# A change to a kernel

A Trainium2 kernel in Tile for eight cores. Each change is traced through the code before it is run; then its result is given, and at the end why.

## The inputs

From the reference program:

~~~python
kernel_name = 'mk_seq_preln_d1_jaxref_r8_197ccc'
~~~

The reference program's inputs, by name, type and shape, before any split over the cores:

~~~text
L0_attn_x: bfloat16 [4, 1024, 128]
L0_attn_Wq: bfloat16 [128, 512]
L0_attn_Wkv: bfloat16 [128, 1024]
L0_attn_Wout: bfloat16 [512, 128]
L0_attn_lambda_q1: bfloat16 [32]
L0_attn_lambda_k1: bfloat16 [32]
L0_attn_lambda_q2: bfloat16 [32]
L0_attn_lambda_k2: bfloat16 [32]
L0_attn_gamma: bfloat16 [64]
L0_ffn_sim_matrix: bfloat16 [128, 16]
L0_ffn_gates: bfloat16 [16]
L0_ffn_q_proj: bfloat16 [16, 128, 64]
L0_ffn_k_proj: bfloat16 [16, 128, 64]
L0_ffn_v_proj: bfloat16 [16, 128, 64]
L0_ffn_o_proj: bfloat16 [16, 64, 128]
~~~

## The kernel

This version passes the check below. Lines that stand in the diff are not repeated here, as marked.

~~~python
import math
from collections import deque
from contextlib import ExitStack
import numpy as np
import concourse.bass as bass
import concourse.tile as tile
from concourse import mybir
from concourse.libnrt import (
    PhysicalAddress,
    get_dma_mask_from_physical,
    logical_to_physical_core_id,
)
F32 = mybir.dt.float32
BF = mybir.dt.bfloat16
AF = mybir.ActivationFunctionType
OP = mybir.AluOpType
LAMBDA_INIT = 0.8 - 0.6 * math.exp(-0.3 * 1)
NPASS = 4
NEG = -1e30
BIG = 1e30
def input_shard_spec():
    return {}
def _phys(arm, rank):
    first = arm.logical - arm.logical % 8
    return logical_to_physical_core_id(first + rank, arm.node_id_4, trn_type="TRN2")
def kernel(tc, ins, outs):
    nc = tc.nc
    out = outs[0]
    x = ins["L0_attn_x"]
    with ExitStack() as es:
        const = es.enter_context(tc.sbuf_pool(name="const", bufs=1))
        work = es.enter_context(tc.sbuf_pool(name="work", bufs=2))
        ppool = es.enter_context(tc.sbuf_pool(name="ppool", bufs=4))
        psS = es.enter_context(tc.psum_pool(name="psS", bufs=3))
        psA = es.enter_context(tc.psum_pool(name="psA", bufs=1))
# ... lines 36 to 43 stand in the diff
        x5 = x.rearrange("b (i p two) c -> b two p i c", i=4, two=2, p=128)
        xq = const.tile([128, 4, 128], BF, name="xq")
        xo = const.tile([128, 4, 128], BF, name="xo")
        src = x5[bass.ds(bidx, 1), bass.ds(par, 1)].rearrange("b t p i c -> (b t p) i c")
        nc.sync.dma_start(out=xq[:], in_=src)
        src = x5[bass.ds(bidx, 1), bass.ds(1 - par, 1)].rearrange("b t p i c -> (b t p) i c")
        nc.sync.dma_start(out=xo[:], in_=src)
        wq = const.tile([128, 512], BF, name="wq")
        wkv = const.tile([128, 1024], BF, name="wkv")
        nc.scalar.dma_start(out=wq[:], in_=ins["L0_attn_Wq"][:, :])
        nc.scalar.dma_start(out=wkv[:], in_=ins["L0_attn_Wkv"][:, :])
        ptab = nc.inline_tensor(
            np.stack([np.full((128,), NEG, np.float32), np.zeros((128,), np.float32)]),
            name="ptab",
        )
        pb32 = const.tile([128, 128], F32, name="pb32")
        nc.sync.dma_start(
            out=pb32[:], in_=ptab[bass.ds(par, 1), :].rearrange("a c -> (a c)").partition_broadcast(128)
        )
        lamv = const.tile([128, 4, 32], BF, name="lamv")
        for i, n in enumerate(["q1", "k1", "q2", "k2"]):
            nc.sync.dma_start(
                out=lamv[:, i, :], in_=ins["L0_attn_lambda_" + n][:].partition_broadcast(128)
            )
        gcol = const.tile([128, 1], BF, name="gcol")
        for i in range(2):
            nc.sync.dma_start(
                out=gcol[64 * i : 64 * i + 64, :], in_=ins["L0_attn_gamma"][:].unsqueeze(1)
            )
        wout = const.tile([128, 4, 128], BF, name="wout")
        nc.sync.dma_start(
            out=wout[:], in_=ins["L0_attn_Wout"].rearrange("(a p) c -> p a c", p=128)
        )
        simt = const.tile([128, 16], BF, name="simt")
        nc.sync.dma_start(out=simt[:], in_=ins["L0_ffn_sim_matrix"][:, :])
        gat = const.tile([128, 16], BF, name="gat")
        nc.sync.dma_start(out=gat[:], in_=ins["L0_ffn_gates"][:].partition_broadcast(128))
        wqk2 = const.tile([128, 16, 2, 64], BF, name="wqk2")
        wv2 = const.tile([128, 16, 64], BF, name="wv2")
        wo2 = const.tile([128, 8, 128], BF, name="wo2")
        nc.sync.dma_start(out=wqk2[:, :, 0, :], in_=ins["L0_ffn_q_proj"].rearrange("e c d -> c e d"))
        nc.sync.dma_start(out=wqk2[:, :, 1, :], in_=ins["L0_ffn_k_proj"].rearrange("e c d -> c e d"))
        nc.sync.dma_start(out=wv2[:], in_=ins["L0_ffn_v_proj"].rearrange("e c d -> c e d"))
        nc.sync.dma_start(
            out=wo2[:],
# ... lines 89 to 126 stand in the diff
                pattern=[[-2, 8], [-1, 2], [0, 64]], channel_multiplier=1,
            )
# ... lines 129 to 203 stand in the diff
            S = sbank([128, 2, 512], F32, "S")
            Ss[n, j] = S
            for kk in range(4):
                for b in range(2):
                    rows = slice(64 * b, 64 * b + 64)
                    nc.tensor.matmul(
                        S[:, b, kk * 128 : kk * 128 + 128], KT[c][rows, 4 * g + kk, :],
                        QT[p][rows, j, c, :], start=True, stop=True, skip_group_check=True,
                    )
        def ex(n, j):
            P = ppool.tile([128, 2, 4, 128], BF, name="P")
            Ps[n, j] = P
            S = Ss.pop((n, j))
            nc.scalar.activation(
                P[:].rearrange("p b m q -> p b (m q)"), S[:], AF.Exp, scale=32.0 ** -0.5
            )
# ... lines 220 to 247 stand in the diff
                replica_groups=groups,
                shared_outs=[t[:] for t in gath] + [t[:] for t in kvr],
                sems=2 * NPASS,
            )
        )
        def arms():
            return tc.SwitchCoreId([mybir.EngineType.Pool], n=256)
        def send(dst_ap, src_ap, arm, rank, sem):
            ph = _phys(arm, rank)
            pa = PhysicalAddress.from_phys(ph)
            mask = get_dma_mask_from_physical(arm.pa.phys, ph)
            cc.remote_dma(
                dst_ap, src_ap, remote_sem=sem, pid=pa.pnc, routing_id=arm.pa.rid,
                dma_engine_mask=mask,
            )
        def n_engines(arm, src_rank, dst_rank):
            return bin(get_dma_mask_from_physical(_phys(arm, src_rank), _phys(arm, dst_rank))).count("1")
        nlam = const.tile([128, 1], F32, name="nlam")
        woutg = const.tile([128, 4, 128], BF, name="woutg")
        simn = const.tile([128, 16], BF, name="simn")
        sig = const.tile([128, 16], F32, name="sig")
        parb = const.tile([128, 128], BF, name="parb")
        def derived():
            lprod = const.tile([128, 2, 32], F32, name="lprod")
            nc.vector.tensor_tensor(lprod[:, 0, :], lamv[:, 0, :], lamv[:, 1, :], OP.mult)
            nc.vector.tensor_tensor(lprod[:, 1, :], lamv[:, 2, :], lamv[:, 3, :], OP.mult)
# ... lines 274 to 281 stand in the diff
            nc.vector.tensor_scalar(gsc[:], gcol[:], 1.0 - LAMBDA_INIT, None, op0=OP.mult)
# ... lines 283 to 315 stand in the diff
            eng = nc.vector if tail else nc.gpsimd
            O1 = A[:, h0 : h0 + G, 0, 0:64]
            O2 = A[:, h0 : h0 + G, 1, 0:64]
            r = work.tile([128, G, 2], F32, name=f"r{G}")
            nc.vector.reciprocal(r[:], A[:, h0 : h0 + G, :, 64])
            nc.vector.tensor_scalar(r[:, :, 1], r[:, :, 1], nlam[:], None, op0=OP.mult)
            att = work.tile([128, G, 64], F32, name=f"att{G}")
# ... lines 323 to 345 stand in the diff
                return sbank(shape, dt, name) if tail else mbank(shape, dt, name)
            an = attn_n[p % 2][:].rearrange("p h d -> p (h d)")
            x1 = work.tile([128, 128], F32, name="x1")
            tp = bank([128, 4, 128], BF, "atp")
            for ch in range(4):
# ... lines 351 to 357 stand in the diff
            nc.vector.tensor_tensor(x1[:], op[:], xq[:, p, :], OP.add)
            st = work.tile([128, 6], F32, name="st2")
            nc.vector.bn_stats(out=st[:], in_=x1[:])
            mv = work.tile([128, 2], F32, name="mv2")
# ... lines 362 to 383 stand in the diff
            nc.vector.memset(L[:, 16:24], NEG)
            nc.vector.scalar_tensor_tensor(
                L[:, 0:16], lg[:], rs[:, 1:2], sig[:], op0=OP.mult, op1=OP.subtract
            )
            mx = work.tile([128, 8], F32, name="mx")
            nc.vector.max(out=mx[:], in_=L[:, 0:16])
            ia = work.tile([128, 2], F32, name="ia")
            nc.vector.tensor_scalar(ia[:, 0:1], mx[:, 0:1], 0.0, None, op0=OP.is_le)
            nc.vector.tensor_scalar(ia[:, 1:2], mx[:, 0:1], 0.0, None, op0=OP.max)
            w = work.tile([128, 16], F32, name="w")
# ... lines 394 to 400 stand in the diff
            rp = work.tile([128, 24], F32, name="rp")
            nc.vector.match_replace(
                out=rp[:], in_to_replace=tk[:], in_values=L[:], imm_value=BIG
            )
            mk = work.tile([128, 16], F32, name="mk")
            nc.vector.tensor_scalar(
                mk[:], rp[:, 0:16], BIG, ia[:, 0:1], op0=OP.is_equal, op1=OP.mult
            )
# ... lines 409 to 415 stand in the diff
            )
# ... lines 417 to 428 stand in the diff
                for e0 in range(0, 16, 4):
                    ps = bank([128, 4, 128], F32, "rwb")
                    for e in range(4):
                        nc.tensor.matmul(ps[:, e, :], sel[:, e0 + e, :], rwT[:], start=True, stop=True)
                    nc.vector.tensor_tensor(
                        hsT[:, e0 : e0 + 4, :], ps[:],
                        h2T[:].unsqueeze(1).to_broadcast([128, 4, 128]), OP.mult,
                    )
                for e0 in range(0, 8, 4):
                    ps = bank([128, 4, 128], F32, "rwb")
                    for e in range(4):
                        nc.tensor.matmul(
                            ps[:, e, :], sel2[:, e0 + e, :, :].rearrange("p a d -> p (a d)"), rwT[:],
                            start=True, stop=True,
                        )
                    nc.scalar.copy(rwb2[:, e0 : e0 + 4, :], ps[:])
            else:
                nc.sync.dma_start(out=rwd[p][:, :], in_=rwT[:])
                rwb = work.tile([128, 16, 128], BF, name="rwbS")
                nc.sync.dma_start(
                    out=rwb[:].rearrange("p e t -> p (e t)"),
                    in_=rwd[p][:, :].rearrange("e t -> (e t)").partition_broadcast(128),
                )
                rv = rwd[p][:, :].rearrange("(j two) t -> two j t", two=2)
                for k in range(2):
# ... lines 454 to 479 stand in the diff
            nc.vector.tensor_copy(
                kv[p][:, 0:128].rearrange("p (a d) -> p a d", a=2),
                kq[:, 128:192].unsqueeze(1).to_broadcast([128, 2, 64]),
            )
            nc.vector.tensor_copy(q2T[:], kq[:, 0:128])
# ... lines 485 to 497 stand in the diff
            bi = 0
# ... lines 499 to 505 stand in the diff
                        S2[:, k * 128 : k * 128 + 128], s_[j][:, 128:256], q2T[:],
                        start=True, stop=True, skip_group_check=True,
                    )
                    if diag:
                        nc.tensor.matmul(
                            S2[:, k * 128 : k * 128 + 128], ident[:],
                            (trib if s_ is kv else parb)[:], start=False, stop=True,
                            skip_group_check=True,
                        )
                nc.scalar.activation(
                    P2[:, bi : bi + len(ch), :].rearrange("p a q -> p (a q)"),
# ... lines 517 to 523 stand in the diff
                    pv[:, 0:128], s_[j][:, 0:128], P2[:, bi, :],
                    start=(bi == 0), stop=(bi == nb_ - 1), skip_group_check=True,
                )
                nc.tensor.matmul(
                    pv[:, 128:129], P2[:, bi, :], ones[:, 0:1],
                    start=False, stop=(bi == nb_ - 1), skip_group_check=True,
                )
            rl = work.tile([128, 1], F32, name="rl")
            pvb = work.tile([128, 128], BF, name="pvb")
            nc.vector.tensor_copy(pvb[:], pv[:, 0:128])
            nc.vector.reciprocal(rl[:], pv[:, 128:129])
            mxT = work.tile([128, 8, 128], BF, name="mxT")
            for e0 in range(0, 8, 4):
                nc.vector.tensor_tensor(
# ... lines 538 to 544 stand in the diff
                    o2[:], mxT[:, j, :], wo2[:, j, :], start=(j == 0), stop=(j == 7)
                )
            ob = gath[p][:, 0, :]
            nc.vector.scalar_tensor_tensor(ob, o2[:], rl[:], x1[:], op0=OP.mult, op1=OP.add)
            for arm in arms():
                me = arm.logical % 8
                if me != 0:
                    send(gath[p][:, me, :], ob, arm, 0, cc.sems[NPASS + p])
                else:
                    cc.wait_inc(
                        cc.sems[NPASS + p], sum(n_engines(arm, s, 0) for s in range(1, 8)),
                        acquire=[gath[p][:]],
                    )
            ov = out.rearrange("b (i p two) c -> i p b (two c)", i=4, two=2, p=128)
# ... lines 559 to 623 stand in the diff
~~~

## The check

Each version is built for the chip and then run in the instruction-level simulator with its race detector on. The run must end, and the outputs must be finite and agree with the reference within bounds. A version can fail by a data race, a semaphore race, a deadlock, NaN or inf, wrong values, a read of memory that it has not written, or a refusal by the build. The simulator fills memory that was never written with NaN and refuses most reads of bytes that still belong to an earlier tile. Tile gives a tile its slot at its first write; tiles of one tag take their slots in the order in which the code first writes them, while other ready work may be reordered; a deadlock over slots is found when the kernel is built.

## Change 1, to the kernel above

~~~diff
--- before.py
+++ after.py
@@ -36,8 +36,20 @@
         psM = es.enter_context(tc.psum_pool(name="psM", bufs=1))
         def sbank(shape, dt, name):
             return psS.tile(shape, dt, name=name, tag="S")
+        mtile = psM.tile([128, 512], F32, name="mtile")
+        mturn = [0]
         def mbank(shape, dt, name):
-            return psM.tile(shape, dt, name=name, tag="m")
+            n = 1
+            for d in shape[1:]:
+                n *= d
+            mturn[0] ^= 1
+            v = mtile[0 : shape[0], 256 * mturn[0] : 256 * mturn[0] + 256]
+            if dt != F32:
+                v = v.bitcast(dt)
+            v = v[:, 0:n]
+            if len(shape) == 3:
+                v = v.rearrange("p (a b) -> p a b", a=shape[1])
+            return v
         pid = nc.sync.partition_id()
         bidx = pid // 2
         par = pid % 2
@@ -89,38 +101,46 @@
             in_=ins["L0_ffn_o_proj"].rearrange("e d c -> (e d) c").rearrange("(j p) c -> p j c", p=128),
         )
         ident = const.tile([128, 128], BF, name="ident")
-        nc.vector.memset(ident[:], 0.0)
-        nc.gpsimd.affine_select(
-            out=ident[:], in_=ident[:], compare_op=OP.not_equal, fill=1.0, base=0,
-            pattern=[[-1, 128]], channel_multiplier=1,
-        )
         phalf = const.tile([128, 16], F32, name="phalf")
-        nc.vector.memset(phalf[:], 0.5)
         nhalf = const.tile([128, 16], F32, name="nhalf")
-        nc.vector.memset(nhalf[:], -0.5)
+        pexp = const.tile([128, 2], F32, name="pexp")
         warm = const.tile([128, 1], F32, name="warm")
-        nc.scalar.activation(warm[:], phalf[:, 0:1], AF.Exp)
         ones = const.tile([128, 128], BF, name="ones")
-        nc.vector.memset(ones[:], 1.0)
+        hmask = const.tile([128, 2], F32, name="hmask")
         V = const.tile([128, 8, 8, 65], BF, name="V")
-        nc.gpsimd.memset(V[:, :, :, 64:65], 1.0)
         gath = [const.tile([128, 8, 128], BF, name=f"gath{p}") for p in range(NPASS)]
         kv = [const.tile([128, 256], BF, name=f"kv{p}") for p in range(NPASS)]
         kvr = [const.tile([128, 256], BF, name=f"kvr{p}") for p in range(NPASS)]
+        trib = const.tile([128, 128], BF, name="trib")
+        sel = const.tile([16, 16, 128], BF, name="sel")
+        sel2 = const.tile([16, 8, 2, 64], BF, name="sel2")
+        def early_consts():
+            nc.vector.memset(ident[:], 0.0)
+            nc.vector.memset(phalf[:], 0.5)
+            nc.vector.memset(nhalf[:], -0.5)
+            nc.vector.memset(pexp[:, 0:1], 0.5)
+            nc.vector.memset(pexp[:, 1:2], -0.5)
+            nc.vector.memset(ones[:], 1.0)
+            for g in range(4):
+                nc.vector.memset(hmask[32 * g : 32 * g + 32, g % 2 : g % 2 + 1], 1.0)
+                nc.vector.memset(hmask[32 * g : 32 * g + 32, 1 - g % 2 : 2 - g % 2], 0.0)
+            nc.gpsimd.affine_select(
+                out=ident[:], in_=ident[:], compare_op=OP.not_equal, fill=1.0, base=0,
+                pattern=[[-1, 128]], channel_multiplier=1,
+            )
+            nc.scalar.activation(warm[:], phalf[:, 0:1], AF.Exp)
+            nc.gpsimd.memset(V[:, :, :, 64:65], 1.0)
         def late_consts():
-            trib = const.tile([128, 128], BF, name="trib")
             nc.gpsimd.memset(trib[:], 0.0)
             nc.gpsimd.affine_select(
                 out=trib[:], in_=trib[:], compare_op=OP.is_ge, fill=NEG, base=0,
                 pattern=[[1, 128]], channel_multiplier=-1,
             )
-            sel = const.tile([16, 16, 128], BF, name="sel")
             nc.gpsimd.memset(sel[:], 0.0)
             nc.gpsimd.affine_select(
                 out=sel[:], in_=sel[:], compare_op=OP.not_equal, fill=1.0, base=0,
                 pattern=[[-1, 16], [0, 128]], channel_multiplier=1,
             )
-            sel2 = const.tile([16, 8, 2, 64], BF, name="sel2")
             nc.gpsimd.memset(sel2[:], 0.0)
             nc.gpsimd.affine_select(
                 out=sel2[:], in_=sel2[:], compare_op=OP.not_equal, fill=1.0, base=0,
@@ -129,75 +149,66 @@
             for p in range(NPASS):
                 nc.gpsimd.memset(kv[p][64:128, 128:256], 0.0)
                 nc.gpsimd.memset(gath[p][:], 0.0)
-            return trib, sel, sel2
-        hmask = const.tile([128, 2], F32, name="hmask")
-        for g in range(4):
-            nc.vector.memset(hmask[32 * g : 32 * g + 32, g % 2 : g % 2 + 1], 1.0)
-            nc.vector.memset(hmask[32 * g : 32 * g + 32, 1 - g % 2 : 2 - g % 2], 0.0)
         rwd = [nc.dram_tensor(f"rwd{p}", [16, 128], BF) for p in range(NPASS - 1)]
         hT = const.tile([128, 8, 128], BF, name="hT")
-        tp8 = mbank([128, 8, 128], BF, "tp8")
-        for half, xt in enumerate((xq, xo)):
-            st = work.tile([128, 4, 6], F32, name="st")
-            mv = work.tile([128, 4, 2], F32, name="mv")
-            for i in range(4):
+        tp8 = psA.tile([128, 8, 128], BF, name="tp8", tag="acc")
+        def ln_stats(xt, st, mv, rstd, i0):
+            for i in range(i0, i0 + 2):
                 nc.vector.bn_stats(out=st[:, i, :], in_=xt[:, i, :])
-            for i in range(4):
+            for i in range(i0, i0 + 2):
                 nc.vector.bn_aggr(out=mv[:, i, :], in_=st[:, i, :])
-            rstd = work.tile([128, 4], F32, name="rstd")
-            nc.vector.tensor_scalar(rstd[:], mv[:, :, 1], 1e-5, None, op0=OP.add)
-            nc.gpsimd.tensor_tensor(rstd[:], rstd[:], nhalf[:, 0:4], OP.pow)
-            h = work.tile([128, 4, 128], BF, name="h")
-            nb = work.tile([128, 4], F32, name="nb")
-            nc.vector.scalar_tensor_tensor(
-                nb[:], mv[:, :, 0], -1.0, rstd[:], op0=OP.mult, op1=OP.mult
-            )
-            for i in range(4):
-                if i % 2 == 0:
-                    nc.vector.tensor_scalar(
-                        h[:, i, :], xt[:, i, :], mv[:, i, 0:1], rstd[:, i : i + 1],
-                        op0=OP.subtract, op1=OP.mult,
-                    )
-                else:
-                    nc.scalar.activation(
-                        h[:, i, :], xt[:, i, :], AF.Identity, bias=nb[:, i : i + 1],
-                        scale=rstd[:, i : i + 1],
-                    )
-                nc.tensor.transpose(tp8[:, 4 * half + i, :], h[:, i, :], ident[:])
-            nc.vector.tensor_copy(hT[:, 4 * half : 4 * half + 4, :], tp8[:, 4 * half : 4 * half + 4, :])
+            nc.vector.tensor_scalar(
+                rstd[:, i0 : i0 + 2], mv[:, i0 : i0 + 2, 1], 1e-5, None, op0=OP.add
+            )
+            nc.gpsimd.tensor_tensor(
+                rstd[:, i0 : i0 + 2], rstd[:, i0 : i0 + 2], nhalf[:, 0:2], OP.pow
+            )
+        def ln_tiles(half):
+            return [
+                const.tile([128, 4, 6], F32, name=f"st{half}"),
+                const.tile([128, 4, 2], F32, name=f"mv{half}"),
+                const.tile([128, 4], F32, name=f"rstd{half}"),
+            ]
+        def ln_apply(xt, half, mv, rstd, h, i):
+            nc.vector.tensor_scalar(
+                h[:, i, :], xt[:, i, :], mv[:, i, 0:1], rstd[:, i : i + 1],
+                op0=OP.subtract, op1=OP.mult,
+            )
+            nc.tensor.transpose(tp8[:, 4 * half + i, :], h[:, i, :], ident[:])
+        def ht_evac(b0, n, eng):
+            eng(hT[:, b0 : b0 + n, :], tp8[:, b0 : b0 + n, :])
         QT = [const.tile([128, 2, 4, 128], BF, name=f"QT{p}") for p in range(NPASS)]
         KT = [const.tile([128, 8, 128], BF, name=f"KT{c}") for c in range(4)]
-        def proj_q(ps, p):
-            for c in range(4):
+        def proj_q(ps, p, c0):
+            for c in range(c0, c0 + 2):
                 nc.tensor.matmul(
-                    ps[:, c, :], wq[:, c * 128 : c * 128 + 128], hT[:, p, :],
+                    ps[:, c - c0, :], wq[:, c * 128 : c * 128 + 128], hT[:, p, :],
                     start=True, stop=True, skip_group_check=True,
                 )
-        def proj_k(ps, c, g):
+        def proj_kx(ps, c, b0, n):
             nc.tensor.matmul(
                 ps, wkv[:, c * 128 : c * 128 + 128],
-                hT[:, 4 * g : 4 * g + 4, :].rearrange("c b t -> c (b t)"), start=True, stop=True,
-            )
-        def evac_k(ps, c, g):
-            nc.vector.tensor_copy(
-                KT[c][:, 4 * g : 4 * g + 4, :].rearrange("p a t -> p (a t)"), ps
-            )
-        def proj_v(ps, c, g):
-            for kk in range(4):
+                hT[:, b0 : b0 + n, :].rearrange("c b t -> c (b t)"), start=True, stop=True,
+                skip_group_check=True,
+            )
+        def evac_kx(ps, c, b0, n):
+            nc.vector.tensor_copy(KT[c][:, b0 : b0 + n, :].rearrange("p a t -> p (a t)"), ps)
+        def proj_vx(ps, c, b0, n):
+            for kk in range(n):
                 nc.tensor.matmul(
-                    ps[:, kk * 128 : kk * 128 + 128], hT[:, 4 * g + kk, :],
+                    ps[:, kk * 128 : kk * 128 + 128], hT[:, b0 + kk, :],
                     wkv[:, 512 + c * 128 : 512 + c * 128 + 128],
                     start=True, stop=True, skip_group_check=True,
                 )
-        def evac_v(ps, c, g):
+        def evac_vx(ps, c, b0, n):
             nc.vector.tensor_copy(
-                V[:, 4 * g : 4 * g + 4, 2 * c : 2 * c + 2, 0:64],
-                ps.rearrange("p (k h d) -> p k h d", k=4, h=2),
-            )
-        acc = psA.tile([128, 2, 2, 65], F32, name="acc")
+                V[:, b0 : b0 + n, 2 * c : 2 * c + 2, 0:64],
+                ps.rearrange("p (k h d) -> p k h d", k=n, h=2),
+            )
         accS = [const.tile([128, 8, 2, 65], F32, name=f"accS{i}") for i in range(2)]
         Ss = {}
         Ps = {}
+        accs = [None]
         def qk(n, j):
             p, cg = divmod(n, 8)
             c, g = divmod(cg, 2)
@@ -220,28 +231,16 @@
         def pvmm(n, j):
             c, g = divmod(n % 8, 2)
             P = Ps.pop((n, j))
+            if g == 0 and j == 0:
+                t = psA.tile([128, 512], F32, name="acc", tag="acc")
+                accs[0] = t[:, 0:260].rearrange("p (b j d) -> p b j d", b=2, j=2)
             for b in range(2):
                 for kk in range(4):
                     nc.tensor.matmul(
-                        acc[:, b, j, :], P[:, b, kk, :], V[:, 4 * g + kk, 2 * c + b, :],
+                        accs[0][:, b, j, :], P[:, b, kk, :], V[:, 4 * g + kk, 2 * c + b, :],
                         start=(g == 0 and j == 0 and b == 0 and kk == 0),
                         stop=(g == 1 and kk == 3), skip_group_check=True,
                     )
-        qps = sbank([128, 2, 512], F32, "qps")
-        proj_q(qps[:, 0, :].rearrange("p (c t) -> p c t", c=4), 0)
-        proj_k(qps[:, 1, :], 0, 0)
-        for j in range(2):
-            nc.scalar.activation(
-                QT[0][:, j, :, :].rearrange("p c t -> p (c t)"), qps[:, 0, :], AF.Identity,
-                scale=hmask[:, j : j + 1],
-            )
-        evac_k(qps[:, 1, :], 0, 0)
-        kps = sbank([128, 2, 512], F32, "kps")
-        proj_k(kps[:, 0, :], 0, 1)
-        evac_k(kps[:, 0, :], 0, 1)
-        proj_v(kps[:, 1, :], 0, 0)
-        evac_v(kps[:, 1, :], 0, 0)
-        trib, sel, sel2 = late_consts()
         groups = [list(range(8))]
         cc = es.enter_context(
             tc.collective(
@@ -274,8 +273,9 @@
             lsum = const.tile([128, 2], F32, name="lsum")
             nc.vector.tensor_reduce(lsum[:], lprod[:], mybir.AxisListType.X, OP.add)
             lexp = const.tile([128, 2], F32, name="lexp")
+            yield 2
             nc.scalar.activation(lexp[:], lsum[:], AF.Exp)
-            yield
+            yield 3
             nc.vector.tensor_tensor(nlam[:], lexp[:, 1:2], lexp[:, 0:1], OP.subtract)
             nc.vector.tensor_scalar(nlam[:], nlam[:], -LAMBDA_INIT, None, op0=OP.add)
             gsc = const.tile([128, 1], F32, name="gsc")
@@ -283,33 +283,35 @@
             nc.vector.tensor_scalar(woutg[:], wout[:], gsc[:], None, op0=OP.mult)
             sgx = const.tile([128, 16], F32, name="sgx")
             nc.vector.tensor_scalar(sgx[:], gat[:], -1.0, 80.0, op0=OP.mult, op1=OP.min)
+            yield 2
             nc.scalar.activation(sgx[:], sgx[:], AF.Exp)
             sqf = const.tile([128, 16], F32, name="sqf")
             nc.vector.tensor_tensor(sqf[:], simt[:], simt[:], OP.mult)
             sq = const.tile([128, 16], BF, name="sq")
             nc.vector.tensor_copy(sq[:], sqf[:])
+            yield 2
             cps = mbank([128, 16], F32, "cps")
             nc.tensor.matmul(cps[:], ones[:], sq[:], start=True, stop=True)
-            yield
             cn = const.tile([128, 16], F32, name="cn")
             nc.vector.tensor_scalar(cn[:], cps[:], 1e-24, None, op0=OP.max)
             nc.gpsimd.tensor_tensor(cn[:], cn[:], nhalf[:], OP.pow)
             nc.vector.tensor_scalar(sgx[:], sgx[:], 1.0, None, op0=OP.add)
             nc.vector.reciprocal(sig[:], sgx[:])
-            yield
+            yield 5
             nc.vector.tensor_tensor(simn[:], simt[:], cn[:], OP.mult)
             pd = const.tile([128, 128], F32, name="pd")
             nc.vector.tensor_tensor(pd[:], ident[:], pb32[:], OP.mult)
             nc.vector.tensor_tensor(parb[:], trib[:], pd[:], OP.add)
-            yield
+            yield 1
         def projq_gen(p):
-            ps = mbank([128, 4, 128], F32, "pq")
-            proj_q(ps, p)
-            for j in range(2):
-                nc.vector.tensor_scalar(
-                    QT[p][:, j, :, :], ps[:], hmask[:, j : j + 1], None, op0=OP.mult
-                )
-            yield
+            for c0 in (0, 2):
+                ps = mbank([128, 2, 128], F32, "pq")
+                proj_q(ps, p, c0)
+                for j in range(2):
+                    nc.vector.tensor_scalar(
+                        QT[p][:, j, c0 : c0 + 2, :], ps[:], hmask[:, j : j + 1], None, op0=OP.mult
+                    )
+                yield 1
         attn_n = [const.tile([128, 8, 64], BF, name=f"attn_n{i}") for i in range(2)]
         def norm(p, h0, G, tail):
             A = accS[p % 2]
@@ -323,23 +325,20 @@
             t2 = work.tile([128, G, 64], F32, name=f"t2{G}")
             eng.tensor_tensor(att[:], O1, r[:, :, 0:1].to_broadcast([128, G, 64]), OP.mult)
             eng.tensor_tensor(t2[:], O2, r[:, :, 1:2].to_broadcast([128, G, 64]), OP.mult)
-            yield
             eng.tensor_tensor(att[:], att[:], t2[:], OP.add)
             eng.tensor_tensor(t2[:], att[:], att[:], OP.mult)
-            yield
-            yield
+            yield 4 if G == 4 else 3
             ms = work.tile([128, G], F32, name=f"ms{G}")
             nc.vector.tensor_reduce(ms[:], t2[:], mybir.AxisListType.X, OP.add)
-            nc.vector.tensor_scalar(ms[:], ms[:], 1.0 / 64.0, None, op0=OP.mult)
             nc.gpsimd.tensor_tensor(ms[:], ms[:], phalf[:, 0:G], OP.pow)
-            yield
-            nc.vector.tensor_scalar(ms[:], ms[:], 1e-8, None, op0=OP.add)
+            yield 2
+            nc.vector.tensor_scalar(ms[:], ms[:], 0.125, 1e-8, op0=OP.mult, op1=OP.add)
             nc.vector.reciprocal(ms[:], ms[:])
             nc.vector.tensor_tensor(
                 attn_n[p % 2][:, h0 : h0 + G, :], att[:],
                 ms[:].unsqueeze(2).to_broadcast([128, G, 64]), OP.mult,
             )
-            yield
+            yield 1
         x1s = {}
         def ffn(p, tail):
             def bank(shape, dt, name):
@@ -351,7 +350,7 @@
                 nc.tensor.transpose(tp[:, ch, :], an[:, ch * 128 : ch * 128 + 128], ident[:])
             aT = work.tile([128, 4, 128], BF, name="aT")
             nc.vector.tensor_copy(aT[:], tp[:])
-            yield
+            yield 1
             op = bank([128, 128], F32, "op")
             for ch in range(4):
                 nc.tensor.matmul(op[:], aT[:, ch, :], woutg[:, ch, :], start=(ch == 0), stop=(ch == 3))
@@ -362,22 +361,23 @@
             nc.vector.bn_aggr(out=mv[:], in_=st[:])
             rs = work.tile([128, 2], F32, name="rs")
             nc.vector.tensor_scalar(rs[:, 0:1], mv[:, 1:2], 1e-5, None, op0=OP.add)
-            nc.gpsimd.tensor_tensor(rs[:, 0:1], rs[:, 0:1], nhalf[:, 0:1], OP.pow)
-            yield
+            nc.vector.reciprocal(rs[:, 0:1], rs[:, 0:1])
+            nc.vector.scalar_tensor_tensor(
+                rs[:, 1:2], mv[:, 1:2], 128.0, rs[:, 0:1], op0=OP.mult, op1=OP.mult
+            )
+            nc.vector.tensor_scalar(rs[:, 1:2], rs[:, 1:2], 1e-24, None, op0=OP.max)
+            nc.gpsimd.tensor_tensor(rs[:], rs[:], pexp[:], OP.pow)
+            yield 2
             h2 = work.tile([128, 128], BF, name="h2")
             nc.vector.tensor_scalar(
                 h2[:], x1[:], mv[:, 0:1], rs[:, 0:1], op0=OP.subtract, op1=OP.mult
             )
-            nc.vector.tensor_tensor(rs[:, 1:2], rs[:, 0:1], rs[:, 0:1], OP.mult)
-            nc.vector.tensor_tensor(rs[:, 1:2], rs[:, 1:2], mv[:, 1:2], OP.mult)
-            nc.vector.tensor_scalar(rs[:, 1:2], rs[:, 1:2], 128.0, 1e-24, op0=OP.mult, op1=OP.max)
-            nc.gpsimd.tensor_tensor(rs[:, 1:2], rs[:, 1:2], nhalf[:, 0:1], OP.pow)
-            yield
+            yield 1
             tp = bank([128, 128], BF, "h2t")
             nc.tensor.transpose(tp[:], h2[:], ident[:])
             h2T = work.tile([128, 128], BF, name="h2T")
             nc.vector.tensor_copy(h2T[:], tp[:])
-            yield
+            yield 1
             lg = bank([128, 16], F32, "lg")
             nc.tensor.matmul(lg[:], h2T[:], simn[:], start=True, stop=True)
             L = work.tile([128, 24], F32, name="L")
@@ -394,7 +394,6 @@
             nc.vector.tensor_scalar(
                 w[:], L[:, 0:16], 0.0, ia[:, 1:2], op0=OP.max, op1=OP.subtract
             )
-            nc.scalar.activation(w[:], w[:], AF.Exp)
             tk = work.tile([128, 8], F32, name="tk")
             nc.vector.memset(tk[:, 2:8], NEG)
             nc.vector.tensor_copy(tk[:, 0:2], mx[:, 0:2])
@@ -409,7 +408,9 @@
             nc.vector.scalar_tensor_tensor(
                 mk[:], L[:, 0:16], 0.0, mk[:], op0=OP.is_gt, op1=OP.max
             )
-            yield
+            yield 2
+            nc.scalar.activation(w[:], w[:], AF.Exp)
+            yield 2
             ws = work.tile([128, 1], F32, name="ws")
             nc.vector.scalar_tensor_tensor(
                 w[:], w[:], 1.0, mk[:], op0=OP.mult, op1=OP.mult, accum_out=ws[:]
@@ -417,12 +418,12 @@
             nc.vector.reciprocal(ws[:], ws[:])
             rw = work.tile([128, 16], BF, name="rw")
             nc.vector.tensor_scalar(rw[:], w[:], ws[:], None, op0=OP.mult)
-            yield
+            yield 1
             tr = bank([16, 128], BF, "tr")
             nc.tensor.transpose(tr[:], rw[:], ident[:])
             rwT = work.tile([16, 128], BF, name="rwT")
             nc.vector.tensor_copy(rwT[:], tr[:])
-            yield
+            yield 1
             hsT = work.tile([128, 16, 128], BF, name="hsT")
             rwb2 = work.tile([128, 8, 128], BF, name="rwb2")
             if tail:
@@ -454,26 +455,25 @@
                     nc.sync.dma_start(
                         out=rwb2[64 * k : 64 * k + 64, :, :], in_=rv[k].partition_broadcast(64)
                     )
-                yield
-                yield
-                yield
-                yield
+                yield 7
                 for e0 in range(0, 16, 8):
                     nc.vector.tensor_tensor(
                         hsT[:, e0 : e0 + 8, :], rwb[:, e0 : e0 + 8, :],
                         h2T[:].unsqueeze(1).to_broadcast([128, 8, 128]), OP.mult,
                     )
-                    yield
+                    yield 1
             kq = bank([128, 192], F32, "kq")
             for e in range(16):
                 nc.tensor.matmul(
                     kq[:, 0:128], wqk2[:, e, :, :].rearrange("p a d -> p (a d)"), hsT[:, e, :],
                     start=(e == 0), stop=(e == 15), skip_group_check=True,
                 )
+            if not tail:
+                yield 1
             for e in range(16):
                 nc.tensor.matmul(
                     kq[:, 128:192], hsT[:, e, :], wv2[:, e, :],
-                    start=False, stop=(e == 15), skip_group_check=True,
+                    start=(e == 0), stop=(e == 15), skip_group_check=True,
                 )
             q2T = work.tile([128, 128], BF, name="q2T")
             nc.vector.tensor_copy(kv[p][0:64, 128:256], kq[64:128, 0:128])
@@ -485,13 +485,17 @@
             for arm in arms():
                 me = arm.logical % 8
                 send(kvr[p][:], kv[p][:], arm, me ^ 1, cc.sems[p])
+            yield 3
+            for arm in arms():
+                me = arm.logical % 8
                 cc.wait_inc(cc.sems[p], n_engines(arm, me ^ 1, me), acquire=[kvr[p][:]])
-            yield
+            yield 1
             blocks = [(kv, p)] + [(s_, j) for j in range(p) for s_ in (kv, kvr)] + [(kvr, p)]
             nb_ = len(blocks)
             P2 = work.tile([128, 8, 128], BF, name="P2")
             S2t = {}
-            chunks = [blocks[i : i + 4] for i in range(0, nb_ - 1, 4)]
+            CH = 4 if tail else 2
+            chunks = [blocks[i : i + CH] for i in range(0, nb_ - 1, CH)]
             if len(chunks[-1]) and chunks[-1][-1] == (kvr, p):
                 chunks[-1] = chunks[-1][:-1]
             chunks.append([(kvr, p)])
@@ -499,7 +503,7 @@
             for ch in chunks:
                 if not ch:
                     continue
-                S2 = bank([128, 512], F32, "S2")
+                S2 = bank([128, CH * 128], F32, "S2")
                 for k, (s_, j) in enumerate(ch):
                     diag = j == p
                     nc.tensor.matmul(
@@ -517,7 +521,7 @@
                     S2[:, 0 : len(ch) * 128], AF.Exp, scale=0.125,
                 )
                 bi += len(ch)
-                yield
+                yield 1
             pv = bank([128, 130], F32, "pv")
             for bi, (s_, j) in enumerate(blocks):
                 nc.tensor.matmul(
@@ -538,7 +542,7 @@
                     mxT[:, e0 : e0 + 4, :], rwb2[:, e0 : e0 + 4, :],
                     pvb[:].unsqueeze(1).to_broadcast([128, 4, 128]), OP.mult,
                 )
-            yield
+            yield 1
             o2 = bank([128, 128], F32, "o2")
             for j in range(8):
                 nc.tensor.matmul(
@@ -559,65 +563,126 @@
             nc.sync.dma_start(
                 out=ov[p], in_=gath[p][:].rearrange("p (b two) c -> p b (two c)", two=2)
             )
-            yield
-        bg = deque()
+            yield 1
+        bg = []
         def hook(k=1):
-            for _ in range(k):
-                while bg:
+            for g in list(bg):
+                g[0] -= 1
+                if g[0] <= 0 and k > 0:
                     try:
-                        next(bg[0])
-                        break
+                        g[0] = next(g[1])
+                        k -= 1
                     except StopIteration:
-                        bg.popleft()
-        def kproj_gen(c, g):
-            ps = mbank([128, 512], F32, "pk")
-            proj_k(ps[:], c, g)
-            evac_k(ps[:], c, g)
-            yield
-        def vproj_gen(c, g):
-            ps = mbank([128, 512], F32, "pvv")
-            proj_v(ps[:], c, g)
-            evac_v(ps[:], c, g)
-            yield
+                        bg.remove(g)
+        def add(g):
+            bg.append([0, g])
+        def kv_gen(c):
+            for g in range(2):
+                for b0 in (4 * g, 4 * g + 2):
+                    ps = mbank([128, 256], F32, "pk")
+                    proj_kx(ps[:], c, b0, 2)
+                    evac_kx(ps[:], c, b0, 2)
+                    ps = mbank([128, 256], F32, "pvv")
+                    proj_vx(ps[:], c, b0, 2)
+                    evac_vx(ps[:], c, b0, 2)
+                    yield 1
+        def kv_gens():
+            for c in range(1, 4):
+                yield from kv_gen(c)
         E = mybir.EngineType
         LAST = {1: (0, 4), 2: (4, 2), 3: (6, 2)}
-        with ExitStack():
+        with tc.manual_schedule(engines={E.PE, E.Activation, E.DVE, E.Pool}):
+            early_consts()
+            st0, mv0, rstd0 = ln_tiles(0)
+            st1, mv1, rstd1 = ln_tiles(1)
+            h0 = const.tile([128, 4, 128], BF, name="h0")
+            h1 = const.tile([128, 4, 128], BF, name="h1")
+            ln_stats(xq, st0, mv0, rstd0, 0)
+            ln_stats(xq, st0, mv0, rstd0, 2)
+            ln_apply(xq, 0, mv0, rstd0, h0, 0)
+            ln_apply(xq, 0, mv0, rstd0, h0, 1)
+            ht_evac(0, 2, nc.scalar.copy)
+            ln_stats(xo, st1, mv1, rstd1, 0)
+            ln_apply(xq, 0, mv0, rstd0, h0, 2)
+            ln_apply(xq, 0, mv0, rstd0, h0, 3)
+            ht_evac(2, 2, nc.scalar.copy)
+            qps = sbank([128, 2, 512], F32, "qps")
+            kps = sbank([128, 2, 512], F32, "kps")
+            proj_q(qps[:, 0, 0:256].rearrange("p (c t) -> p c t", c=2), 0, 0)
+            proj_q(qps[:, 0, 256:512].rearrange("p (c t) -> p c t", c=2), 0, 2)
+            proj_kx(kps[:, 0, 0:256], 0, 0, 2)
+            proj_kx(kps[:, 0, 256:512], 0, 2, 2)
+            proj_vx(qps[:, 1, :], 0, 0, 4)
+            def qevac(j, c0, n):
+                nc.scalar.activation(
+                    QT[0][:, j, c0 : c0 + n, :].rearrange("p c t -> p (c t)"),
+                    qps[:, 0, c0 * 128 : (c0 + n) * 128], AF.Identity, scale=hmask[:, j : j + 1],
+                )
+            qevac(0, 0, 1)
+            qevac(1, 0, 1)
+            evac_kx(kps[:, 0, 0:256], 0, 0, 2)
+            evac_kx(kps[:, 0, 256:512], 0, 2, 2)
+            ln_stats(xo, st1, mv1, rstd1, 2)
+            qevac(0, 1, 3)
+            qevac(1, 1, 3)
             qk(0, 0)
+            ln_apply(xo, 1, mv1, rstd1, h1, 0)
+            ln_apply(xo, 1, mv1, rstd1, h1, 1)
+            ht_evac(4, 2, nc.vector.tensor_copy)
+            evac_vx(qps[:, 1, :], 0, 0, 4)
+            ln_apply(xo, 1, mv1, rstd1, h1, 2)
+            ln_apply(xo, 1, mv1, rstd1, h1, 3)
+            ht_evac(6, 2, nc.vector.tensor_copy)
+            ex(0, 0)
+            proj_kx(kps[:, 1, 0:256], 0, 4, 2)
+            proj_kx(kps[:, 1, 256:512], 0, 6, 2)
+            evac_kx(kps[:, 1, 0:256], 0, 4, 2)
+            evac_kx(kps[:, 1, 256:512], 0, 6, 2)
+            vps = sbank([128, 2, 512], F32, "vps")
+            proj_vx(vps[:, 0, :], 0, 4, 4)
+            evac_vx(vps[:, 0, :], 0, 4, 4)
             qk(0, 1)
-            bg.append(vproj_gen(0, 1))
-            for c in range(1, 4):
-                for g in range(2):
-                    bg.append(kproj_gen(c, g))
-                    bg.append(vproj_gen(c, g))
-            bg.append(projq_gen(1))
-            bg.append(derived())
+            late_consts()
+            add(kv_gens())
+            add(derived())
             NR = 8 * NPASS
+            def evac_acc(n):
+                p, cg = divmod(n, 8)
+                c, g = divmod(cg, 2)
+                if g == 1:
+                    nc.vector.tensor_copy(accS[p % 2][:, 2 * c : 2 * c + 2, :, :], accs[0])
+                    if p == NPASS - 1:
+                        if c in LAST:
+                            for _ in norm(p, *LAST[c], True):
+                                pass
+                    elif c in LAST:
+                        bg.insert(0, [0, norm(p, *LAST[c], False)])
+                    if c == 3 and p < NPASS - 1:
+                        add(ffn(p, False))
             for n in range(NR):
                 p, cg = divmod(n, 8)
                 c, g = divmod(cg, 2)
-                ex(n, 0)
+                if n > 0:
+                    ex(n, 0)
                 ex(n, 1)
                 if n + 1 < NR:
                     qk(n + 1, 0)
                     qk(n + 1, 1)
-                if n == 0:
-                    hook(1)
+                if n > 0:
+                    pvmm(n - 1, 1)
+                    evac_acc(n - 1)
+                if cg == 2 and p < NPASS - 1:
+                    add(projq_gen(p + 1))
+                hook(2)
                 pvmm(n, 0)
-                hook(2 if n == 0 else 1)
-                pvmm(n, 1)
-                if g == 1:
-                    nc.vector.tensor_copy(accS[p % 2][:, 2 * c : 2 * c + 2, :, :], acc[:])
                 hook(2)
-                if p == NPASS - 1:
-                    if g == 1 and c in LAST:
-                        for _ in norm(p, *LAST[c], True):
-                            pass
-                elif cg == 7:
-                    if p < NPASS - 2:
-                        bg.append(projq_gen(p + 2))
-                    bg.append(norm(p, 0, 8, False))
-                    bg.append(ffn(p, False))
-            while bg:
-                hook()
-            for _ in ffn(NPASS - 1, True):
-                pass
+            pvmm(NR - 1, 1)
+            evac_acc(NR - 1)
+        last = [0, ffn(NPASS - 1, True)]
+        bg.append(last)
+        while bg:
+            for g in list(bg):
+                try:
+                    next(g[1])
+                except StopIteration:
+                    bg.remove(g)
~~~

### Trace

1. The hunks, in the diff's order.
 - `mbank` now returns views of one tile, `mtile` [128,512] F32 (2 KiB, one bank), with halves alternated by `mturn`.
 - Constants are first written in `early_consts`/`late_consts`; `pexp` is new.
 - `tp8` moves to psA under tag "acc". `ln_stats` works on two blocks, the K and V projection helpers take a block count, and `acc` is allocated per `c`.
 - The prologue projections move into the schedule block.
 - `derived`, `projq_gen`, `norm` and `ffn` yield delays. `norm` folds 1/64 into 0.125, and `ffn` computes `rs` with one two-column pow.
 - `kq` gains a yield, and its second group uses `start=(e == 0)`. `send` and `wait_inc` are split by `yield 3`. S2 chunks shrink to 2 outside the tail.
 - `bg` becomes a list of `[delay, generator]`, and `hook(k)` advances up to k due generators in list order.
 - The main loop runs under `tc.manual_schedule`, with `evac_acc`, `kv_gens`, and `norm` inserted at the front of `bg`.

2. PSUM space. Tag "S" takes 3 x 4 KiB = 6 banks, `mtile` takes 1 and tag "acc" takes 1, which makes 8 of 8. `tp8` is 8*128*2 = 2048 bytes per partition and `acc` is 512*4 = 2048. This fits exactly.

3. Does "acc" with one slot block? `tp8` is last read by `ht_evac(6, 2, ...)`, and the first `acc` write is `pvmm(0,0)`, which comes later. At n=2, `pvmm(1,1)` and `evac_acc(1)` precede `pvmm(2,0)`, which opens the next tile. Each reuse follows the last read in written order, so no cycle forms.

4. Slots of tag "S" in written order are `qps`, `kps`, S(0,0), `vps`, S(0,1). `vps` can take the slot of `qps`, whose last reader `evac_vx(qps[:, 1, :], ...)` is written earlier. S(0,1) can take the slot of `kps` after its last `evac_kx`, if no other slot is free before. This closes.

5. Can a `start=True` in one half of `mtile` harm the other half? By the Trainium skill's PSUM page, `first_mm` clears the written bits of the whole 2 KiB bank on the quadrants written, but not the data. Only an accumulation group left open would suffer. `op`, `pv` and the S2 diagonal pairs run with no yield inside. `kq[:,0:128]` finishes its 16 matmuls before `yield 1`, and the second group opens with its own start. No open group is cut.

6. The half kept across a yield is `kq`. In later passes the only other `mbank` user beside `ffn` is `projq_gen`, with one call per step. One intervening call lands in the other half, and `kq` is due at the next hook near the head of the list. No overwrite is established here.

7. Algebra. `ms` becomes sqrt(sum)*0.125, which equals sqrt(sum/64). In `rs`, column 0 is (1/(var+eps))^0.5 and column 1 is (128*var/(var+eps))^-0.5. Both match the old formulas.

8. The scheduler by hand, with hooks 2n and 2n+1 belonging to iteration n, each with k=2. `kv_gens` heads the list and steps at hooks 0 to 11, so two steps (c=1, g=0) precede `qk(2,...)`, and later blocks also arrive in time. `derived` steps at hooks 0, 2 and 5 (`nlam`), 7, 9 and 14 (`simn`, `parb`). `projq_gen(1)` steps at hooks 4 and 6. `nlam` is therefore written before the first `norm`.

9. `norm` for pass 0. `LAST = {1: (0, 4), 2: (4, 2), 3: (6, 2)}`.
 - `evac_acc(3)` at n=4 inserts norm(0,4). It runs at hook 8 (`yield 4`), 12 (`yield 2`) and 14, where it writes heads 0 to 3.
 - `evac_acc(5)` at n=6 inserts norm(4,2). It runs at hook 12 (`yield 3`) and hook 15 (`yield 2`), so its `attn_n` write is due at hook 17.
 - At hook 13 `kv_gens` ends. At hook 15 norm(0,4) and `derived` both end.

10. `evac_acc(7)` runs at n=8, before hook 16. It does `bg.insert(0, [0, norm(p, *LAST[c], False)])` for heads 6 and 7, then `add(ffn(p, False))`, which appends `[0, g]`. The list is [norm(6,2), norm(4,2), ffn(0)].

11. Does anything hold `ffn(0)` until both norms are done? At hook 16 norm(6,2) goes to -1, runs its first part and yields 3, leaving k=1. norm(4,2) goes from 2 to 1 and is not due. `ffn(0)` goes from 0 to -1 with k=1, so `next(g[1])` runs it. The removed deque advanced only `bg[0]` until it stopped, so `norm` always finished before `ffn`. The new list has no such barrier.

12. The first part of `ffn` has no yield before its transposes: `an = attn_n[p % 2][:].rearrange("p h d -> p (h d)")`, then `nc.tensor.transpose(tp[:, ch, :], an[:, ch * 128 : ch * 128 + 128], ident[:])` for ch 0 to 3. Chunks 0 and 1 are heads 0 to 3, already written. Chunk 2 is heads 4 and 5, first written at hook 17. Chunk 3 is heads 6 and 7, first written near hook 21.

13. Could earlier bytes cover chunks 2 and 3? `attn_n` is `const.tile([128, 8, 64], BF, name=f"attn_n{i}")`, and the only printed write is the last multiply of `norm`. Index 0 belongs to pass 0 here, and no memset touches it. Dependency tracking orders accesses as they are traced, so the later writes become write-after-read and cannot supply these values. The transposes read 256 columns of bytes with no writer.

14. Remaining places, briefly. `wait_inc(cc.sems[p], ...)` still follows its `send` with its own semaphore, so the split adds no second incrementer. `hmask`, `trib`, `sel` and `ident` are written before their first uses in the new order.

15. Weighing. PSUM space, slots and written bits close. The early `ffn(0)` step is fixed by Python list order, so it happens on every schedule and every core, in pass 0. The forecast is a read of never-written `attn_n0` columns by the transposes. The fill would show as NaN from there on, so E is the near alternative.

Verdict before the run: it reads memory that it has not written, or goes out of bounds (chance of passing: 5 in 100).

### Result

The version produced NaN or inf.

~~~text
concourse.bass_interp.WorkerFailure: Worker process crashed during simulation: 1 (exit code 1), 2 (exit code 1), 3 (exit code 1), 4 (exit code 1), 5 (exit code 1), 6 (exit code 1), 7 (exit code 1), 8 (exit code 1)
Worker 1 raised bass_rust.NonfiniteError: mtile_112 has 32768 nan elements, 50%
(The other workers' errors are in this exception's `raised`, and on stderr.)
~~~

## Trying a fix

Steps 11 and 12 found it. Chunks 2 and 3 of the bf16 `atp` view of `mtile` are 128 x 256 = 32768 of 65536 elements, the printed 50%. `ffn` must start only after all three `norm` writes; a completion count, unlike a fixed delay, holds under any hook contention.

~~~diff
--- before.py
+++ after.py
@@ -339,5 +339,7 @@
                 ms[:].unsqueeze(2).to_broadcast([128, G, 64]), OP.mult,
             )
-            yield 1
+            ndone[p] += 1
+            yield 1
+        ndone = [0] * NPASS
         x1s = {}
         def ffn(p, tail):
@@ -577,4 +579,8 @@
         def add(g):
             bg.append([0, g])
+        def ffn_after_norms(p):
+            while ndone[p] < len(LAST):
+                yield 1
+            yield from ffn(p, False)
         def kv_gen(c):
             for g in range(2):
@@ -659,5 +665,5 @@
                         bg.insert(0, [0, norm(p, *LAST[c], False)])
                     if c == 3 and p < NPASS - 1:
-                        add(ffn(p, False))
+                        add(ffn_after_norms(p))
             for n in range(NR):
                 p, cg = divmod(n, 8)
~~~

The count reaches 3 only after every head of `attn_n` is written, so the transposes have writers. `ffn(0)` now starts at hook 21 and later passes shift too. By hand, at most one `mbank` call falls between the two `kq` groups, and `ffn(2)` receives before the tail reads `kvr[2]`. The risk is `x1`: three passes overlap in the drain on two slots, though no cycle is apparent. Chance of passing: 77 in 100.

The patched version failed with a data race.

~~~text
concourse.bass_interp.WorkerRaceCondition: Worker process crashed during simulation: 1 (exit code 1)
Worker 1 raised bass_rust.RaceCondition: Multi-core race on gath0_154: prior op issued by core 0, current op issued by core 5 (detected on core 0)
WRITE(gath0_154) without proper synchronization with prior op WRITE(gath0_154) which is core 0 Pool instruction #19, but this WRITE is only synchronized with core 0 Pool instructions through #4.
Prior Instruction I-326 :  PL Memset wait:S[Pool_88]>=13 out=[dt.bfloat16@gath0_154_set:[[1024, 128], [1, 1024]]] mode=Const constant=0  update:S[Pool_88]++1 layer=timed_kernel
[cut]
~~~

### A second try, on top of the first

The run gives no NaN report, so the first fault appears gone and a second one that it hid now shows. Core 5's `send` into `gath[0]` on core 0 is not ordered after core 0's Pool memset, instruction #19, wait `Pool_88`>=13; it is synchronized only through #4. The message is cut after that. The old kernel called `late_consts()`, which clears `gath`, before `tc.collective(... shared_outs=...)`. The change calls it inside the schedule block, after the buffers were shared, so the peers' permission to write likely covers only the earlier Pool work. A repair can clear all four `gath` tiles before the collective. Dropping the memset would not do, because cores other than 0 also read the whole of `gath[p]` for the output. The `kv` memset is local and may stay; `kvr` has no memset.

~~~diff
--- before.py
+++ after.py
@@ -149,5 +149,4 @@
             for p in range(NPASS):
                 nc.gpsimd.memset(kv[p][64:128, 128:256], 0.0)
-                nc.gpsimd.memset(gath[p][:], 0.0)
         rwd = [nc.dram_tensor(f"rwd{p}", [16, 128], BF) for p in range(NPASS - 1)]
         hT = const.tile([128, 8, 128], BF, name="hT")
@@ -242,4 +241,6 @@
                         stop=(g == 1 and kk == 3), skip_group_check=True,
                     )
+        for p in range(NPASS):
+            nc.gpsimd.memset(gath[p][:], 0.0)
         groups = [list(range(8))]
         cc = es.enter_context(
~~~

The four memsets again precede the collective, as in the passing kernel, so a peer's write should be ordered after them for every pass. No tile grows and no slot moves. The new risk is small: four Pool instructions now stand outside the manual schedule and ahead of `early_consts`, with no operand in common. The overlap of three passes over `x1` in the drain and any fault later in the run remain possible. Chance of passing: 82 in 100.

The patched version passed the check.

The run confirms both patches together: the check ends clean, though nothing was run on a chip. The patch cures both faults. The count holds `ffn(p, False)` back only until its own three `norm` writes, and the `gath` clears return to before the collective, so the rest of `late_consts` stays in the schedule block. A waiting `ffn` uses up one of a hook's two steps at each poll. The pass does not prove the hand counts around `kq` and `x1`.

## Why change 1 failed

The deciding rule for the first fault is the code's: `hook` starts any due generator while `k` lasts, whereas the old deque finished its front first and so kept `norm` ahead of `ffn`. On a chip, pass 0 would multiply stale SBUF bytes in place of heads 4 to 7; the code shows this harm, though no chip run exists.

The second fault has its own rule. A buffer listed in `shared_outs` may be written by peers, so a local write to the bytes that they write must be ordered against theirs, and a clear must come before them. The old kernel had that order because its clears were written before `tc.collective`. A clear written after it, with no wait that a peer's `send` depends on, can land before or after the peer's data, and landing after would erase that data.

The trace in hindsight. Steps 10 to 12 decided the first fault. The hook counts hold on recount: `nlam` at hook 5, norm(0,4) at 8, 12 and 14, norm(4,2) at 12 and 15 with its write at 17, norm(6,2) at 16, 19 and 21. Step 15 and the verdict missed the class of failure: they put a read of never-written memory first and NaN only as "the near alternative".

Step 6 left the overlap around `kq` open, and the patched version passed with its yield in place. Step 13 rested on the printed writes to `attn_n`, with some lines left out.

Step 14 checked semaphores and the first uses of constants, but not the `gath` memsets that moved past the collective, and step 15 found no second fault. A look at which writes to `shared_outs` had changed sides of `tc.collective` would have shown the race.

To carry over. When a FIFO of generators becomes a list with delays, run the list by hand up to each step that reads what another generator writes, and check that every producer of that input has already issued its write. When initialisation moves, check also that every clear of bytes that peers write is still ordered before their writes, either by standing before the collective that shares the buffer or by a wait that the peers' sends depend on.
